# A change to a kernel

A Trainium2 kernel in raw Bass. Each change is traced through the code before it is run; then its result is given, and at the end why.

## The inputs

From the reference program:

~~~python
kernel_name = 'mk_vit_tower_cls_d2_tok_img512_r4_6244b1'
~~~

The reference program's inputs, by name, type and shape:

~~~text
x: float32 [32, 3, 64, 64]
cls_tok: float32 [1, 1, 128]
L0_tok_W: float32 [128, 768]
L0_tok_b: float32 [128]
L0_attn_wq: complex64 [8, 16, 16]
L0_attn_wk: complex64 [8, 16, 16]
L0_attn_wv: complex64 [8, 16, 16]
L0_attn_w1: complex64 [128, 128]
L0_attn_w2: complex64 [128, 128]
L0_attn_gn_scale: float32 [128]
L0_attn_gn_bias: float32 [128]
L0_ffn_gate_w: float32 [8, 128]
L0_ffn_gate_b: float32 [8]
L0_ffn_sw1: float32 [2, 512, 128]
L0_ffn_sb1: float32 [2, 512]
L0_ffn_sw2: float32 [2, 128, 512]
L0_ffn_sb2: float32 [2, 128]
L0_ffn_rw1: float32 [8, 512, 128]
L0_ffn_rb1: float32 [8, 512]
L0_ffn_rw2: float32 [8, 128, 512]
L0_ffn_rb2: float32 [8, 128]
L1_attn_w_qkv: float32 [128, 1536]
L1_attn_b_qkv: float32 [1536]
L1_attn_th1: float32 [8, 8]
L1_attn_th2: float32 [8, 8]
L1_attn_w_out: float32 [512, 128]
L1_attn_b_out: float32 [128]
L1_ffn_Wg: float32 [128, 32]
L1_ffn_W1: float32 [32, 128, 128]
L1_ffn_b1: float32 [32, 128]
L1_ffn_W2: float32 [32, 128, 128]
L1_ffn_b2: float32 [32, 128]
~~~

## The kernel

This version passes the check below. Parts that the changes do not touch are left out, as marked.

~~~python
from contextlib import ExitStack
import numpy as np
import concourse.bass as bass
from concourse import mybir
F32 = mybir.dt.float32
I32 = mybir.dt.int32
U32 = mybir.dt.uint32
F32R = mybir.dt.float32r
BF16 = mybir.dt.bfloat16
ALU = mybir.AluOpType
ACT = mybir.ActivationFunctionType
AX = mybir.AxisListType
B, S, D = 32, 17, 128
T = B * S
IMGS = 7
GT = IMGS * S
G = -(-T // GT)
KC = 6
H, E16 = 8, 16
EA, FF, FC = 10, 512, 4
NS = 2
ER = EA - NS
BS = 128
NB = (2 * T + ER * (BS - 1)) // BS
QUADS = NB // 4
REGION = 1024
REGION_BITS = 10
ROOMS = 64 * BS
RW = D + 4
SPARE = 16 * BS
RING = 3
WRING = 8
NX = 8
STEPS = 4
WIDE = FF + FC + FC * D
SHARED_BANKS = (6, 7, 6, 7, 6)
DH = 64
HALF = T // 2
NEAR = 2 * GT
PARTS = (slice(0, NEAR), slice(NEAR, T))
QK_BANKS = ((0, 1, 2, 3), (4, 5, 2, 3))
HC = 4
EM = 32
CAP = int(np.ceil(1.25 * 2 * T / EM))
PAIRS = EM // 2
ROOM = 64
TAKEN = 48
WHOLE = 112
WHOLE_LAST = 64
STRIDE = 1024
SPARE_ROOM = 5 * BS
PIECES = ((0, 2), (2, 8), (8, PAIRS))
LAST = G - 1
BY_POW = 2
FILLS = 17
ROUTER_BANK = (0, 1, 0, 1, 5)
TURN_BANK = (5, 0, 4, 0)
FILL_BANK = (7, None, 0, 2)
VG_BANKS = (5, 6, 7, 5, 6)
V_BANKS = (7, 6)
EPS = 1e-5
def rows(g):
    return min(GT, T - g * GT)
def cols(g):
    return slice(g * GT, g * GT + rows(g))
def build(nc, dram, out):
    with ExitStack() as ctx:
        def sb(name, shape, dt=F32):
            return ctx.enter_context(nc.sbuf_tensor(name, shape, dt))
        def sb_in(scope, name, shape, dt=F32):
            return scope.enter_context(nc.sbuf_tensor(name, shape, dt))
        def sem(name):
            return ctx.enter_context(nc.semaphore(name))
        ps = ctx.enter_context(nc.psum_tensor("ps", [128, 8, 512], F32))
        ident = sb("ident", [128, 128])
        gate_w = sb("gate_w", [128, ER])
        gate_b = sb("gate_b", [1, ER])
        iota = sb("iota", [GT, EM])
        route_c = sb("route_c", [GT, STEPS + ER * ER + NX])
        room_base = sb("room_base", [1, ER + EM], BF16)
        zeros = sb("zeros", [128, 5 * RW])
        eps_col = sb("eps_col", [GT, 1])
        warm = sb("warm", [1, 1])
        sb2_all = sb("sb2_all", [GT, NS, D])
        pair_ids = sb("pair_ids", [GT, 2 * G], I32)
        spare_row = sb("spare_row", [128, NB], U32)
        result_row = sb("result_row", [128, NB], U32)
        xm = sb("xm", [128, G, 2, RW])
        ln_std = sb("ln_std", [GT, G])
        ones_row = sb("ones_row", [NS, 128])
        b1_cols = sb("b1_cols", [128, NS * FC])
        b2_all = sb("b2_all", [128, ER, D])
        one = sb("one", [128, 1])
        filler = sb("filler", [128, 512], BF16)
        minus_half = sb("minus_half", [GT, 1])
        ln_var = sb("ln_var", [GT, G])
        w_qkv = sb("w_qkv", [128, 3 * H * DH])
        b_qk = sb("b_qk", [128, 8])
        b_v = sb("b_v", [GT, H * DH])
        th1 = sb("th1", [GT, H * H])
        th2 = sb("th2", [HC * S, 2, H])
        sel_m = sb("sel_m", [GT, S])
        w_out = sb("w_out", [128, 4, D])
        b_out = sb("b_out", [GT, D])
        block = sb("block", [GT, GT])
        block_scaled = sb("block_scaled", [GT, GT])
        router_w = sb("router_w", [128, EM])
        before = sb("before", [GT, GT], BF16)
        ones = sb("ones", [GT, GT], BF16)
        moe_b1 = sb("moe_b1", [128, EM])
        h = sb("h", [GT, G, D])
        xn = sb("xn", [GT, G, D])
        xT = sb("xT", [128, T])
        bn = sb("bn", [GT, G, 6])
        mv = sb("mv", [GT, G, 2])
        ln_rstd = sb("ln_rstd", [GT, G])
        top8 = sb("top8", [GT, G, 8])
        top_i = sb("top_i", [GT, G, 8], U32)
        first2 = sb("first2", [GT, G, 2, ER], BF16)
        either = sb("either", [GT, G, ER], BF16)
        room_of = sb("room_of", [GT, 4, ER])
        room = sb("room", [128, G, 2], U32)
        over = sb("over", [GT, ER, STEPS])
        n_blocks = sb("n_blocks", [GT, ER])
        n_before = sb("n_before", [GT, ER, ER])
        start_at = sb("start_at", [GT, ER])
        past = sb("past", [1, NX, ER - 1])
        past_room = sb("past_room", [1, NX, ER - 1])
        room_step = sb("room_step", [1, ER - 1])
        room_sum = sb("room_sum", [1, NX])
        block_of = sb("block_of", [1, NX], I32)
        room_at = sb("room_at", [1, NX], I32)
        top_e = sb("top_e", [GT, G, 8])
        e_sum = sb("e_sum", [GT, G])
        pair_w = sb("pair_w", [GT, G, 2])
        marks2 = sb("marks2", [GT, G, 2, EM], BF16)
        place_of = sb("place_of", [GT, 2, EM])
        slot_rank = sb("slot_rank", [GT, G, 2])
        first_slot = sb("first_slot", [GT, G, 2])
        own_slot = sb("own_slot", [GT, G, 2])
        slot = sb("slot", [128, G, 2], U32)
        gap = sb("gap", [GT, G, 2])
        gap_sum = sb("gap_sum", [GT, G])
        pair_w2 = sb("pair_w2", [GT, G, 2])
        carried = sb("carried", [GT, G])
        fallback = sb("fallback", [GT, G])
        kept = sb("kept", [GT, G])
        result_row2 = sb("result_row2", [128, PAIRS], U32)
        mix_w = sb("mix_w", [GT, H, H, S])
        mix2_w = sb("mix2_w", [HC * S, 2, H, S])
# ... lines 151 to 233 left out
        embed_done = sem("embed_done")
        xn_ready = sem("xn_ready")
        var_ready = sem("var_ready")
        rstd_ready = sem("rstd_ready")
# ... lines 238 to 313 left out
        proj1_done = sem("proj1_done")
        h_joined = sem("h_joined")
        h_biased = sem("h_biased")
        rooms2_zero = sem("rooms2_zero")
        rank2_done = sem("rank2_done")
        slot_ready = sem("slot_ready")
        gap_ready = sem("gap_ready")
        gap_exp = sem("gap_exp")
        scattered2 = sem("scattered2")
        x2_loaded = [sem(f"x2_loaded{p}") for p in range(len(PIECES))]
        x2_turned = sem("x2_turned")
# ... lines 325 to 336 left out
        rooms = nc.dram_tensor("rooms", (ROOMS, RW), F32).ap()
        rooms2 = nc.dram_tensor("rooms2", (EM * STRIDE, RW), F32).ap()
        o_rows = nc.dram_tensor("o_rows", (SPARE + 2 * T, D), F32).ap()
# ... lines 340 to 343 left out
        def whole(g):
            return WHOLE if g < LAST else WHOLE_LAST
        def pair_rows():
            return o_rows[SPARE:, :].rearrange("(t k) d -> t (k d)", k=2)
        def load_main(eng, tile, loaded_sem, g):
            n = whole(g)
            eng.dma_start(tile[0:n, g, :, :].rearrange("p k d -> p (k d)"),
                          pair_rows()[g * GT:g * GT + n]).then_inc(loaded_sem, 16)
        def load_rest(eng, tile, rest_sem):
            eng.dma_start(tile[WHOLE:GT, 0:LAST, :, :].rearrange("p g k d -> p g (k d)"),
                          pair_rows()[0:LAST * GT].rearrange("(g p) c -> p g c", p=GT)[WHOLE:GT]).then_inc(rest_sem, 16)
            eng.dma_start(tile[WHOLE_LAST:rows(LAST), LAST, :, :].rearrange("p k d -> p (k d)"),
                          pair_rows()[LAST * GT + WHOLE_LAST:T]).then_inc(rest_sem, 16)
        def here(eng, *names):
            for n in names:
                eng.wait_ge(loaded[n], landed[n])
        def halves(ap):
            return ap.rearrange("p (a n) -> p a n", a=2)
        @blk.sync
        def _(sp):
            def load(name, dst, src):
                sp.dma_start(dst, src).then_inc(loaded[name], 16)
# ... lines 366 to 418 left out
            for g in range(G):
                load_main(sp, o_tok, o_loaded[g], g)
            sp.wait_ge(xn_ready, 3 * G)
            load("m1", m1[:], dram["m1"])
            load("m2", m2[:], dram["m2"])
# ... lines 424 to 427 left out
            sp.wait_ge(xb2_zero, 1)
            sp.wait_ge(scattered2, 16 * 2 * G)
            for p, (first, past_) in enumerate(PIECES):
                for half in range(2):
# ... lines 432 to 444 left out
        def _(pool):
            def load(name, dst, src):
                pool.dma_start(dst, src).then_inc(loaded[name], 16)
# ... lines 448 to 463 left out
            def rstd(nth, groups=range(G)):
                for g in groups:
                    pool.wait_ge(var_ready, nth * G + g + 1)
                    nc.gpsimd.tensor_tensor(ln_rstd[:, g:g + 1], ln_var[:, g:g + 1], minus_half[:],
                                            ALU.pow).then_inc(rstd_ready, 1)
# ... lines 469 to 473 left out
            def gates(g):
                n = rows(g)
                pool.wait_ge(silu_ready, g + 1)
                nc.gpsimd.tensor_tensor(gate_s[0:n, g, :], gate[0:n, g, :], gn_scale[0:n, :],
                                        ALU.mult).then_inc(gates_ready, 1)
                nc.gpsimd.tensor_tensor(gate_o[0:n, g, :], gate[0:n, g, :], gn_bias[0:n, :],
                                        ALU.mult).then_inc(gates_ready, 1)
# ... lines 481 to 488 left out
            def spread_rows(b):
                pool.wait_ge(block_out, b + 1)
                nc.gpsimd.indirect_dma_start(
                    o_rows[:], bass.IndirectOffsetOnAxis(ap=result_row[:, b:b + 1], axis=0),
                    o_sb[:, b, :], None).then_inc(o_scattered, 16)
# ... lines 494 to 516 left out
            here(pool, "b_out")
            pool.wait_ge(xn_ready, 3 * G)
            nc.gpsimd.tensor_tensor(h[:], h[:], b_out[:].unsqueeze(1).to_broadcast([GT, G, D]), ALU.add).then_inc(h_biased, 1)
            def scatter2(g):
                n = rows(g)
                pool.wait_ge(slot_ready, g + 1)
                pool.wait_ge(xn_ready, 3 * G + g + 1)
                for k in range(2):
                    if k == 1:
                        pool.wait_ge(xm_ready, G + g + 1)
                    nc.gpsimd.indirect_dma_start(
                        rooms2[:], bass.IndirectOffsetOnAxis(ap=slot[:, g, k:k + 1], axis=0),
                        xm[:, g, k, :], None).then_inc(scattered2, 16)
            def spread_rows2(j):
                past_ = ROOM + TAKEN
                pool.wait_ge(o2_ready, j + 1)
                nc.gpsimd.indirect_dma_start(
                    o_rows[:], bass.IndirectOffsetOnAxis(ap=result_row2[0:past_, j:j + 1], axis=0),
                    o2_sb[0:past_, j, :], None).then_inc(o2_scattered, 16)
# ... lines 536 to 542 left out
        def _(act):
            def turn_out(layer, groups=range(G)):
                for g in groups:
                    act.wait_ge(xn_turned, layer * G + g + 1)
                    nc.scalar.copy(xT[:, cols(g)], ps[:, TURN_BANK[layer] + g % 2, 0:rows(g)]).then_inc(xT_ready, 1)
# ... lines 548 to 559 left out
            def values_out0(g):
                n = rows(g)
                act.wait_ge(vg_done, g + 1)
                nc.scalar.copy(vg[0:n, g, :], ps[0:n, VG_BANKS[g], 0:2 * D + E16]).then_inc(vg_out, 1)
                nc.scalar.activation(gate[0:n, g, :], ps[0:n, VG_BANKS[g], 2 * D:3 * D],
                                     ACT.Silu).then_inc(silu_ready, 1)
            def heads_out(g):
                if g >= 2:
                    act.wait_ge(yc_done, g - 1)
                act.wait_ge(y_done, g + 1)
                nc.scalar.copy(yT_raw[:, g % 2, :, 0:rows(g)],
                               ps[:, 4, 0:2 * GT].rearrange("p (j n) -> p j n", j=2)[:, :, 0:rows(g)]
                               ).then_inc(yT_out, 1)
            def squares(g):
                n = rows(g)
                act.wait_ge(yc_done, g + 1)
                nc.scalar.activation(sq[0:n, g % 2, :, 0:E16], ps[0:n, 5, 0:D].rearrange("p (h e) -> p h e", h=H), ACT.Square,
                                     scale=E16 ** -0.5).then_inc(sq_ready, 1)
            def head_root(g):
                n = rows(g)
                act.wait_ge(gn_inv_ready, g + 1)
                own = slice(g * H, (g + 1) * H)
                nc.scalar.activation(gn_rstd[0:n, own], gn_inv[0:n, own], ACT.Sqrt).then_inc(grstd_ready, 1)
            def z_out(g):
                act.wait_ge(z_turned, g + 1)
                nc.scalar.copy(zT[:, cols(g)], ps[:, 6, 0:rows(g)]).then_inc(zT_ready, 1)
            def deviation(g, nth=1):
                act.wait_ge(aggr_ready, nth * G + g + 1)
                nc.scalar.activation(ln_std[:, g:g + 1], mv[:, g, 1:2], ACT.Sqrt, bias=eps_col[:, 0:1]).then_inc(std_ready, 1)
            def second_copy(g, nth=1):
                act.wait_ge(xn_ready, nth * G + g + 1)
                act.wait_ge(ids_ready, 1)
                nc.scalar.copy(xm[0:rows(g), g, 1, 0:D], xm[0:rows(g), g, 0, 0:D]).then_inc(xm_ready, 1)
            def tokens_out(g):
                turn_out(1, range(g, g + 1))
# ... lines 595 to 655 left out
            def tokens2_out(g):
                turn_out(2, range(g, g + 1))
# ... lines 658 to 674 left out
            def probs_out(g):
                bank = 5 if g < LAST else 2
                act.wait_ge(p_turned, g + 1)
                nc.scalar.copy(pT[:, g % 2, :, 0:rows(g)],
                               ps[0:HC * S, bank, 0:256].rearrange("p (c n) -> p c n", c=2)[:, :, 0:rows(g)]
                               ).then_inc(pT_ready, 1)
            def exponents(g):
                n = rows(g)
                act.wait_ge(mix_read, g + 1)
                nc.scalar.activation(sm_e[0:n, g % 2], sm_e[0:n, g % 2], ACT.Exp).then_inc(sme_ready, 1)
            def attn_out(g, p):
                n = rows(g)
                act.wait_ge(attn_turned, 2 * g + p + 1)
                nc.scalar.copy(attnT[0:n, g % 2, p, :, 0:n],
                               ps[0:n, 4 + 3 * p, 0:4 * GT].rearrange("p (c n) -> p c n", c=4)[:, :, 0:n]
                               ).then_inc(attnT_ready, 1)
            def attended_out(g):
                act.wait_ge(pv_done, g + 1)
                nc.scalar.copy(aoT[:, g % 2, :, 0:rows(g)],
                               ps[:, 3, 0:4 * GT].rearrange("p (c n) -> p c n", c=4)[:, :, 0:rows(g)]
                               ).then_inc(ao_ready, 1)
            def deviation3(g):
                act.wait_ge(aggr_ready, 3 * G + g + 1)
                nc.scalar.activation(ln_std[:, g:g + 1], mv[:, g, 1:2], ACT.Sqrt, bias=eps_col[:, 0:1]).then_inc(std_ready, 1)
            def router_out(g):
                act.wait_ge(xn_turned, 3 * G + g + 1)
                nc.scalar.copy(xT[:, cols(g)], ps[:, ROUTER_BANK[g], 0:rows(g)]).then_inc(xT_ready, 1)
# ... lines 702 to 739 left out
            second_copy(4, 3)
            act.wait_ge(gap_ready, 1)
            nc.scalar.activation(gap[:], gap[:], ACT.Exp).then_inc(gap_exp, 1)
            here(act, "moe_b1")
            def rectified(j):
                act.wait_ge(up2_done, j + 1)
                for half in range(2):
                    e = 2 * j + half
                    at = 2 * ROOM * half + ROOM * half
                    nc.scalar.activation(hid2[:, e, :], ps[:, 2 + j % 2, at:at + ROOM],
                                         ACT.Relu, bias=moe_b1[:, e:e + 1]).then_inc(hid2_ready, 1)
# ... lines 751 to 762 left out
        def _(dve):
            steps = [0]
            def step(ins):
                steps[0] += 1
                ins.then_inc(dve_step, 1)
                dve.wait_ge(dve_step, steps[0])
            def stats(nth, g):
                dve.wait_ge(h_joined, nth * G + g + 1)
                nc.vector.bn_stats(bn[:, g, :], h[:, g, :]).then_inc(stats_ready, 1)
            def aggregate(nth, g):
                dve.wait_ge(stats_ready, nth * G + g + 1)
                nc.vector.bn_aggr(mv[:, g, :], bn[:, g, :]).then_inc(aggr_ready, 1)
            def variance(nth, g):
                dve.wait_ge(aggr_ready, nth * G + g + 1)
                nc.vector.tensor_scalar(ln_var[:, g:g + 1], mv[:, g, 1:2], EPS, None,
                                        ALU.add).then_inc(var_ready, 1)
            def normalise(nth, g):
                dve.wait_ge(rstd_ready, max(nth - 1, 0) * G + g + 1)
                nc.vector.tensor_scalar(xn[:, g, :], h[:, g, :], mv[:, g, 0:1], ln_rstd[:, g:g + 1],
                                        ALU.subtract, ALU.mult).then_inc(xn_ready, 1)
            def layernorm(nth, join):
                for t in range(G + 4):
                    if t < G:
                        join(t).then_inc(h_joined, 1)
                    for late, piece in ((1, stats), (2, aggregate), (3, variance), (4, normalise)):
                        if 0 <= t - late < G:
                            piece(nth, t - late)
            nc.vector.memset(filler[:], 1.0).then_inc(filler_ready, 1)
            dve.wait_ge(zeroed, 1)
            def embedded(g):
                dve.wait_ge(embed_done, g + 1)
                return nc.vector.tensor_copy(h[0:rows(g), g, :], ps[0:rows(g), g, 0:D])
# ... lines 795 to 816 left out
            def heads(ap):
                return ap.rearrange("p (h e) -> p h e", h=H)
# ... lines 819 to 828 left out
            def scale_heads(g):
                n = rows(g)
                dve.wait_ge(yc_gated, g + 1)
                dve.wait_ge(grstd_ready, g + 1)
                nc.vector.tensor_tensor(heads(z[0:n, g, :]), heads(z[0:n, g, :]),
                                        gn_rstd[0:n, g * H:(g + 1) * H].unsqueeze(2).to_broadcast([n, H, E16]),
                                        ALU.mult).then_inc(z_scaled, 1)
            def retained(g):
                n = rows(g)
                dve.wait_ge(ret_done, g + 1)
                nc.vector.tensor_tensor(h[0:n, g, :], ps[0:n, 7, 0:D], h[0:n, g, :], ALU.add).then_inc(h_joined, 1)
            def root_inverse(g, nth=1):
                dve.wait_ge(std_ready, g + 1)
                nc.vector.reciprocal(ln_rstd[:, g:g + 1], ln_std[:, g:g + 1]).then_inc(var_ready, 1)
            def normalised(g, nth=1):
                n = rows(g)
                dve.wait_ge(var_ready, nth * G + g + 1)
                nc.vector.tensor_scalar(xm[0:n, g, 0, 0:D], h[0:n, g, :], mv[0:n, g, 0:1], ln_rstd[0:n, g:g + 1],
                                        ALU.subtract, ALU.mult).then_inc(xn_ready, 1)
            def pick(g):
                n = rows(g)
                dve.wait_ge(logits_done, g + 1)
                own = ps[0:n, 2 + g % 2, 0:ER]
                step(nc.vector.max(top8[0:n, g, :], own))
                nc.vector.max_index(top_i[0:n, g, :], top8[0:n, g, :], own).then_inc(picks_ready, 1)
            def mark(g, count):
                n = rows(g)
                own = slice(g, g + count)
                shape = [n, count, 2, ER]
                dve.wait_ge(picks_ready, g + count)
                nc.vector.tensor_tensor(first2[0:n, own], iota[0:n, 0:ER].unsqueeze(1).unsqueeze(1).to_broadcast(shape),
                                        top_i[0:n, own, 0:2].unsqueeze(3).to_broadcast(shape),
                                        ALU.is_equal).then_inc(pick_marked, count)
                dve.wait_ge(pick_marked, g + count)
                nc.vector.tensor_tensor(either[0:n, own], first2[0:n, own, 0, :], first2[0:n, own, 1, :],
                                        ALU.add).then_inc(first2_ready, count)
            def place(g, count):
                n = rows(g)
                dve.wait_ge(room_done, g + count)
                at = ps[0:n, 4, 0:count * ER].rearrange("p (g e) -> p g e", e=ER).unsqueeze(2).to_broadcast([n, count, 2, ER])
                step(nc.vector.tensor_tensor(room_of[0:n, 0:2 * count].rearrange("p (g k) e -> p g k e", k=2),
                                             first2[0:n, g:g + count], at, ALU.mult))
                with nc.allow_low_precision(reason="whole numbers below 2**24"):
                    if g + count == G:
                        m = rows(LAST)
                        nc.vector.tensor_reduce(room[0:m, LAST, :], room_of[0:m, 2 * count - 2:2 * count],
                                                AX.X, ALU.add).then_inc(room_ready, 1)
                        count = count - 1
                    nc.vector.tensor_reduce(room[0:n, g:g + count, :].rearrange("p g k -> p (g k)"), room_of[0:n, 0:2 * count],
                                            AX.X, ALU.add).then_inc(room_ready, count)
            here(dve, "iota", "gate_w")
            decayed(0)
# ... lines 881 to 949 left out
            def turned_out(b):
                dve.wait_ge(xb_turned, b + 1)
                nc.vector.tensor_copy(xbT[:, b, :], ps[:, 2 + b % 2, 0:BS]).then_inc(xbT_ready, 1)
                nc.vector.tensor_tensor(result_row[:, b:b + 1], xb[:, b, D:D + 1].bitcast(U32), spare_row[:, b:b + 1], ALU.max)
            def shared_joined(g):
                n = rows(g)
                dve.wait_ge(shared_done, g + 1)
                nc.vector.tensor_tensor(h[0:n, g, :], ps[0:n, SHARED_BANKS[g], 0:D], h[0:n, g, :],
                                        ALU.add).then_inc(shared_added, 1)
# ... lines 959 to 987 left out
            def experts_joined(g):
                n = rows(g)
                dve.wait_ge(o_loaded[g], 16)
                dve.wait_ge(o_rest_loaded, 32)
                dve.wait_ge(shared_added, g + 1)
                nc.vector.scalar_tensor_tensor(h[0:n, g, :], o_tok[0:n, g, 0, :], pair_w[0:n, g, 0:1], h[0:n, g, :],
                                               ALU.mult, ALU.add).then_inc(first_added, 1)
            def pair_joined(g):
                n = rows(g)
                dve.wait_ge(first_added, g + 1)
                nc.vector.scalar_tensor_tensor(h[0:n, g, :], o_tok[0:n, g, 1, :], pair_w[0:n, g, 1:2],
                                               h[0:n, g, :], ALU.mult, ALU.add).then_inc(h_joined, 1)
            experts_joined(0)
            pair_joined(0)
# ... lines 1002 to 1015 left out
            def values_out(g):
                n = rows(g)
                dve.wait_ge(v_done, g + 1)
                nc.vector.tensor_tensor(v1[0:n, g, :], ps[0:n, V_BANKS[g % 2], :], b_v[0:n, :],
                                        ALU.add).then_inc(v_out, 1)
# ... lines 1021 to 1038 left out
            def weights_sum(g):
                n = rows(g)
                dve.wait_ge(sme_ready, g + 1)
                step(nc.vector.tensor_reduce(sm_sum[0:n, g % 2], sm_e[0:n, g % 2], AX.X, ALU.add))
            def weights_divided(g):
                n = rows(g)
                step(nc.vector.reciprocal(sm_sum[0:n, g % 2], sm_sum[0:n, g % 2]))
                nc.vector.tensor_tensor(sm_p[0:n, g % 2], sm_e[0:n, g % 2],
                                        sm_sum[0:n, g % 2].unsqueeze(2).to_broadcast([n, H, S]),
                                        ALU.mult).then_inc(smp_ready, 1)
            def attended(g):
                n = rows(g)
                if g == 0:
                    dve.wait_ge(h_biased, 1)
                dve.wait_ge(proj1_done, g + 1)
                nc.vector.tensor_tensor(h[0:n, g, :], ps[0:n, 6, 0:D], h[0:n, g, :],
                                        ALU.add).then_inc(h_joined, 1)
                stats(3, g)
            def masked(g, p):
# ... lines 1058 to 1068 left out
            def normalised3(g):
# ... lines 1070 to 1075 left out
                nc.vector.tensor_scalar(xm[0:n, g, 0, 0:D], h[0:n, g, :], mv[0:n, g, 0:1], ln_rstd[0:n, g:g + 1],
                                        ALU.subtract, ALU.mult).then_inc(xn_ready, 1)
            def pick2(g):
                n = rows(g)
                dve.wait_ge(logits_done, G + g + 1)
                own = ps[0:n, ROUTER_BANK[g], GT:GT + EM]
                step(nc.vector.max(top8[0:n, g, :], own))
                nc.vector.max_index(top_i[0:n, g, :], top8[0:n, g, :], own).then_inc(picks_ready, 1)
            def mark2(g):
                n = rows(g)
                shape = [n, 2, EM]
                dve.wait_ge(picks_ready, G + g + 1)
                nc.vector.tensor_tensor(marks2[0:n, g], iota[0:n].unsqueeze(1).to_broadcast(shape),
                                        top_i[0:n, g, 0:2].unsqueeze(2).to_broadcast(shape),
                                        ALU.is_equal).then_inc(pick_marked, 1)
# ... lines 1091 to 1158 left out
            nc.vector.tensor_tensor(gap[:], top8[:, :, 0:2], top8[:, :, 0:1].to_broadcast([GT, G, 2]),
                                    ALU.subtract).then_inc(gap_ready, 1)
            dve.wait_ge(gap_exp, 1)
            pair_shape = [GT, G, 2]
# ... lines 1163 to 1185 left out
            def pair_biased(j):
                dve.wait_ge(down2_done, j + 1)
                nc.vector.tensor_tensor(o2_sb[:, j, :], ps[:, 4 + j % 2, 0:D], moe_b2[:, j, :], ALU.add).then_inc(o2_ready, 1)
# ... lines 1189 to 1194 left out
            def first_pair(g):
                n = rows(g)
                dve.wait_ge(o2_loaded[g], 16)
                dve.wait_ge(o2_rest_loaded, 32)
                nc.vector.scalar_tensor_tensor(h[0:n, g, :], o2_tok[0:n, g, 0, :], pair_w2[0:n, g, 0:1], h[0:n, g, :],
                                               ALU.mult, ALU.add).then_inc(first_paired, 1)
# ... lines 1201 to 1209 left out
        def _(pe):
            def mm(out_, lhsT, rhs, first=True, last=True):
                return nc.tensor.matmul(out_, lhsT, rhs, start=first, stop=last)
            def turn(ready, base, src, turned, evacuated, after=False, bank=5, banks=2, groups=range(G), between=None,
                     fill_bank=None):
                for g in groups:
                    n = rows(g)
                    pe.wait_ge(ready, base[g])
                    if g >= banks or after:
                        pe.wait_ge(evacuated[0], evacuated[1] + max(g + 1 - banks, 0))
                    nc.tensor.transpose(ps[0:src.shape[2], bank + g % banks, 0:n], src[0:n, g, :],
                                        ident[0:n, 0:n]).then_inc(turned, 1)
                    if between is not None and g >= 1:
                        between(g - 1)
                    if fill_bank is not None and g < G - 1:
                        fill(2, fill_bank)
            def turn_tokens(layer, groups=range(G), between=None):
                turn(xn_ready, [layer * G + g + 1 for g in range(G)], xn, xn_turned, (xT_ready, layer * G),
                     bank=TURN_BANK[layer], banks=2, groups=groups, between=between, fill_bank=FILL_BANK[layer])
            def fill(count, bank):
                for _ in range(count):
                    mm(ps[:, bank, :], filler[:, 0:128], filler[:])
            pe.wait_ge(filler_ready, 1)
            fill(6, 7)
            here(pe, "patch_w")
            for c in range(KC - 1):
                pe.wait_ge(patches_loaded[c], 16)
                for g in range(G):
                    mm(ps[0:rows(g), g, 0:D], patchesT[:, c, cols(g)], patch_w[:, c, :], c == 0, False)
            here(pe, "embed_ind", "embed_rows")
            pe.wait_ge(patches_loaded[KC - 1], 16)
            for g in range(G):
                n = rows(g)
                mm(ps[0:n, g, 0:D], patchesT[:, KC - 1, cols(g)], patch_w[:, KC - 1, :], False, False)
                mm(ps[0:n, g, 0:D], embed_ind[:, 0:n], embed_rows[:], False, True).then_inc(embed_done, 1)
            here(pe, "ident")
            fill(4, 7)
            turn_tokens(0)
            here(pe, "w_proj")
            pe.wait_ge(xT_ready, G)
            for u in range(6):
                if u >= 2:
                    pe.wait_ge(q_out if u % 2 else proj_out, u // 2)
                for a in range(2):
                    last = mm(ps[:, 2 * (u % 2) + a, 0:HALF], w_proj[:, u, :], xT[:, a * HALF:(a + 1) * HALF])
                last.then_inc(proj_done, 1)
            here(pe, "w_vg")
            def values_gates(g):
                if g >= 3:
                    pe.wait_ge(silu_ready, g - 2)
                mm(ps[0:rows(g), VG_BANKS[g], 0:3 * D], xT[:, cols(g)], w_vg[:]).then_inc(vg_done, 1)
            def scores(g):
                n = rows(g)
                for r in range(4):
                    own = slice(32 * r, 32 * r + 32)
                    if g >= 1:
                        pe.wait_ge(s_out, 4 * (g - 1) + r + 1)
                    for j in range(2):
                        dst = ps[0:n, r, 0:4 * GT].rearrange("p (j a n) -> p j a n", j=2, a=2)[:, j, :, 0:n]
                        last = mm(dst, kT[own, j, cols(g)], qT0[own, j, :, cols(g)])
                    last.then_inc(s_done, 1)
            def retain(g):
                n = rows(g)
                pe.wait_ge(vg_out, g + 1)
                pe.wait_ge(s_out, 4 * g + 4)
                if g >= 1:
                    pe.wait_ge(yT_out, g)
                for j in range(2):
                    for a in range(2):
                        for r in range(4):
                            at = a * D + (4 * j + r) * E16
                            last = mm(ps[32 * r:32 * r + 32, 4, j * GT:j * GT + n],
                                      vg[0:n, g, at:at + 32], sd[0:n, g % 2, r, j, a, 0:n], a == 0, a == 1)
                last.then_inc(y_done, 1)
            def centre(g):
                n = rows(g)
                pe.wait_ge(yT_out, g + 1)
                if g == 0:
                    here(pe, "centre_w")
                    pe.wait_ge(silu_ready, 4)
                else:
                    pe.wait_ge(yc_gated, g)
                for j in range(2):
                    last = mm(ps[0:n, 5, j * (D // 2):(j + 1) * (D // 2)], yT_raw[:, g % 2, j, 0:n], centre_w[:])
                last.then_inc(yc_done, 1)
            def turn_z(g):
                n = rows(g)
                pe.wait_ge(gates_ready, 2 * g + 2)
                if g == 0:
                    pe.wait_ge(silu_ready, G)
                else:
                    pe.wait_ge(zT_ready, g)
                mm(ps[0:D, 6, 0:n], gate_o[0:n, g, :], ident[0:n, 0:n], True, False)
                pe.wait_ge(z_scaled, g + 1)
                mm(ps[0:D, 6, 0:n], z[0:n, g, :], ident[0:n, 0:n], False, True).then_inc(z_turned, 1)
            def turn_x(g):
                n = rows(g)
                pe.wait_ge(xn_ready, G + g + 1)
                if g >= 2:
                    pe.wait_ge(xT_ready, G + g - 1)
                elif g == 0:
                    pe.wait_ge(s_out, 4 * G)
                nc.tensor.transpose(ps[0:D, g % 2, 0:n], xm[0:n, g, 0, 0:D], ident[0:n, 0:n]).then_inc(xn_turned, 1)
            def retention_out(g):
                n = rows(g)
                pe.wait_ge(zT_ready, g + 1)
                if g == 0:
                    here(pe, "w_ret_out")
                else:
                    pe.wait_ge(h_joined, G + g)
                mm(ps[0:n, 7, 0:D], zT[:, cols(g)], w_ret_out[:]).then_inc(ret_done, 1)
            def first_logits(g):
                if g >= 2:
                    pe.wait_ge(picks_ready, g - 1)
                dst = ps[0:rows(g), 2 + g % 2, 0:ER]
                mm(dst, ones_row[0:1, 0:rows(g)], gate_b[:], True, False)
                pe.wait_ge(xT_ready, G + g + 1)
                mm(dst, xT[:, cols(g)], gate_w[:], False, True).then_inc(logits_done, 1)
            def rooms_of(g, count):
                n = rows(g)
                pe.wait_ge(yT_out, G)
                if g >= 1:
                    pe.wait_ge(room_ready, g)
                pe.wait_ge(first2_ready, g + count)
                for own in range(g, g + count):
                    dst = ps[0:n, 4, (own - g) * ER:(own - g + 1) * ER]
                    mm(dst, ones[0:1, 0:n], room_base[:, 0:ER], True, False)
                    for f in range(own):
                        mm(dst, ones[:, 0:n], either[:, f, :], False, False)
                    last = mm(dst, before[0:n, 0:n], either[0:n, own, :], False, True)
                last.then_inc(room_done, count)
            def counts():
                for f in range(G):
                    n = rows(f)
                    last = mm(ps[0:GT, 5, 0:ER], ones[0:n, :], either[0:n, f, :], f == 0, f == G - 1)
                last.then_inc(counts_done, 1)
            values_gates(0)
            pe.wait_ge(proj_out, 3)
            pe.wait_ge(q_out, 3)
            scores(0)
            values_gates(1)
            values_gates(2)
            scores(1)
            values_gates(3)
            retain(0)
            scores(2)
            values_gates(4)
            retain(1)
            centre(0)
            scores(3)
            retain(2)
            centre(1)
            scores(4)
            retain(3)
            turn_z(0)
            centre(2)
            retention_out(0)
            retain(4)
            turn_z(1)
            centre(3)
            retention_out(1)
            turn_z(2)
            centre(4)
            here(pe, "gate_w", "gate_b", "before", "ones", "room_base")
            pe.wait_ge(zeroed, 1)
            turn_x(0)
            retention_out(2)
            turn_z(3)
            first_logits(0)
            retention_out(3)
            turn_x(1)
            turn_z(4)
            first_logits(1)
            retention_out(4)
            turn_x(2)
            rooms_of(0, 1)
            first_logits(2)
            turn_x(3)
            rooms_of(1, 2)
            first_logits(3)
            turn_x(4)
            first_logits(4)
            def shared_up(e, c):
                if e or c >= 2:
                    pe.wait_ge(hid_ready, e * FC + (c - 1))
                for a in range(2):
                    last = mm(ps[:, 2 * (c % 2) + a, 0:HALF], w1_s[:, e, c * 128:(c + 1) * 128],
                              xT[:, a * HALF:(a + 1) * HALF])
                last.then_inc(up_done, 1)
            def shared_down(g, experts=range(NS)):
                n = rows(g)
                dst = ps[0:n, SHARED_BANKS[g], 0:D]
                if g >= 2:
                    pe.wait_ge(shared_added, g - 1)
                for e in experts:
                    pe.wait_ge(hid_ready, FC * (e + 1))
                    for c in range(FC):
                        last = mm(dst, hid_s[:, e, c, cols(g)], w2_s[:, e, c, :], e == 0 and c == 0,
                                  e == NS - 1 and c == FC - 1)
                if NS - 1 in experts:
                    last.then_inc(shared_done, 1)
            def turn_block(b):
                pe.wait_ge(xb_loaded[b % ER], 16 * (b // ER + 1))
                if b >= 2:
                    pe.wait_ge(xbT_ready, b - 1)
                nc.tensor.transpose(ps[:, 2 + b % 2, 0:BS], xb[:, b, 0:D], ident[:]).then_inc(xb_turned, 1)
            def block_ups(b):
                pe.wait_ge(xbT_ready, b + 1)
                pe.wait_ge(w_landed[b % WRING], 16 * (b // WRING + 1))
                if b >= 2:
                    pe.wait_ge(block_hid, FC * (b - 1))
                for c in range(FC):
                    last = mm(ps[:, b % 2, c * BS:(c + 1) * BS],
                              w_ring[:, b % WRING, c * 128:(c + 1) * 128],
                              xbT[:, b, :])
                last.then_inc(block_up, 1)
            def block_downs(b):
                pe.wait_ge(block_hid, FC * (b + 1))
                if b >= 2:
                    pe.wait_ge(block_out, b - 1)
                for c in range(FC):
                    last = mm(ps[:, 4 + b % 2, 0:D], hid_b[:, b % RING, c, :],
                              w_ring[:, b % WRING, FF + FC + c * D:FF + FC + (c + 1) * D], c == 0, c == FC - 1)
                last.then_inc(block_down, 1)
            pe.wait_ge(xT_ready, 2 * G)
            pe.wait_ge(shared_loaded, 32)
            shared_up(0, 0)
            rooms_of(3, 2)
            counts()
            for c in range(1, FC):
                shared_up(0, c)
            for c in range(FC):
                shared_up(1, c)
            shared_down(0, (0,))
            pe.wait_ge(hid_ready, NS * FC)
            pe.wait_ge(tables_ready, 1)
            turn_block(0)
            turn_block(1)
            shared_down(0, (1,))
            turn_block(2)
            block_ups(0)
            for b in range(NB):
                if b + 1 < NB:
                    block_ups(b + 1)
                if b + 3 < NB:
                    turn_block(b + 3)
                block_downs(b)
            for g in range(1, G):
                shared_down(g)
            def values(g):
                if g >= 2:
                    pe.wait_ge(v_out, g - 1)
                mm(ps[0:rows(g), V_BANKS[g % 2], :], xT[:, cols(g)], w_qkv[:, 2 * H * DH:]).then_inc(v_done, 1)
            def turn_xn(g):
                turn(xn_ready, [2 * G + f + 1 for f in range(G)], xn, xn_turned, (xT_ready, 2 * G),
                     bank=TURN_BANK[2], groups=(g,))
            def queries_keys(part, units):
                own = PARTS[part]
                for u in units:
                    if 8 * part + u >= 4:
                        pe.wait_ge(qk_out, 8 * part + u - 3)
                    col = u // 2 if u % 2 == 0 else 4 + u // 2
                    mm(ps[:, QK_BANKS[part][u % 4], 0:own.stop - own.start], w_qkv[:, col * 128:(col + 1) * 128],
                       xT[:, own]).then_inc(qk_done, 1)
            here(pe, "w_qkv", "w_out")
            turn_xn(0)
            pe.wait_ge(shared_added, G)
            pe.wait_ge(xT_ready, 2 * G + 1)
            values(0)
            turn_xn(1)
            pe.wait_ge(xT_ready, 2 * G + 2)
            queries_keys(0, (0, 1))
            turn_xn(2)
            queries_keys(0, (2, 3))
            values(1)
            queries_keys(0, (4,))
            turn_xn(3)
            queries_keys(0, (5, 6, 7))
            turn_xn(4)
            values(2)
            pe.wait_ge(xT_ready, 3 * G)
            queries_keys(1, range(4))
            def dots(g):
                n = rows(g)
                if g >= 1:
                    pe.wait_ge(dots_out, 2 * g)
                for c in range(4):
                    for p in range(2):
                        last = mm(ps[0:n, p, c * GT:c * GT + n], k1T[64 * p:64 * p + 64, c, cols(g)],
                                  qT[64 * p:64 * p + 64, c, cols(g)])
                        if c == 3:
                            last.then_inc(dots_done, 1)
            def mix(g):
                n = rows(g)
                pe.wait_ge(dots_out, 2 * g + 2)
                if g >= 1:
                    pe.wait_ge(mix_read, g)
                for hh in range(H):
                    last = mm(ps[0:n, 2, 0:H * S], dots_m[0:n, g % 2, hh % 2, hh // 2, 0:n],
                              mix_w[0:n, hh].rearrange("p g m -> p (g m)"), hh == 0, hh == H - 1)
                last.then_inc(mix_done, 1)
            def turn_probs(g):
                n = rows(g)
                bank = 5 if g < LAST else 2
                pe.wait_ge(smp_ready, g + 1)
                if 1 <= g < LAST:
                    pe.wait_ge(attn_ready, 2 * g)
                flat = sm_p[0:n, g % 2].rearrange("p h m -> p (h m)")
                for c in range(2):
                    last = nc.tensor.transpose(ps[0:HC * S, bank, c * 128:c * 128 + n],
                                               flat[:, c * HC * S:(c + 1) * HC * S], ident[0:n, 0:n])
                last.then_inc(p_turned, 1)
            def mix2(g):
                n = rows(g)
                bank = 5 if g < LAST else 2
                pe.wait_ge(pT_ready, g + 1)
                for c in range(2):
                    last = mm(ps[0:n, bank, 0:H * S], pT[:, g % 2, c, 0:n],
                              mix2_w[:, c].rearrange("p h m -> p (h m)"), c == 0, c == 1)
                last.then_inc(mix2_done, 1)
            def turn_attn(g, p):
                n = rows(g)
                pe.wait_ge(attn_ready, 2 * g + p + 1)
                if g >= 1:
                    pe.wait_ge(attnT_ready, 2 * g + p - 1)
                elif p == 0:
                    pe.wait_ge(v_out, G)
                for i in range(4):
                    last = nc.tensor.transpose(ps[0:n, 4 + 3 * p, i * GT:i * GT + n],
                                               attn[0:n, g % 2, 4 * p + i, 0:n], ident[0:n, 0:n])
                last.then_inc(attn_turned, 1)
            def attend(g):
                n = rows(g)
                pe.wait_ge(attnT_ready, 2 * g + 2)
                if g >= 1:
                    pe.wait_ge(ao_ready, g)
                for hh in range(H):
                    last = mm(ps[64 * (hh % 2):64 * (hh % 2) + 64, 3, (hh // 2) * GT:(hh // 2) * GT + n],
                              v1[0:n, g, hh * DH:(hh + 1) * DH], attnT[0:n, g % 2, hh // 4, hh % 4, 0:n])
                last.then_inc(pv_done, 1)
            def project(g):
                n = rows(g)
                pe.wait_ge(ao_ready, g + 1)
                if g >= 1:
                    pe.wait_ge(h_joined, 3 * G + g)
                for c in range(4):
                    last = mm(ps[0:n, 6, 0:D], aoT[:, g % 2, c, 0:n], w_out[:, c, :], c == 0, c == 3)
                last.then_inc(proj1_done, 1)
            def router_turn(g):
                n = rows(g)
                pe.wait_ge(xn_ready, 3 * G + g + 1)
                if g < 2:
                    pe.wait_ge(dots_out, 2 * G)
                elif g < LAST:
                    pe.wait_ge(slot_ready, g - 1)
                else:
                    pe.wait_ge(attn_ready, 2 * LAST)
                nc.tensor.transpose(ps[0:D, ROUTER_BANK[g], 0:n], xm[0:n, g, 0, 0:D], ident[0:n, 0:n]).then_inc(xn_turned, 1)
            def router_logits(g):
                if g == 0:
                    here(pe, "router_w")
                pe.wait_ge(xT_ready, 3 * G + g + 1)
                mm(ps[0:rows(g), ROUTER_BANK[g], GT:GT + EM], xT[:, cols(g)], router_w[:]).then_inc(logits_done, 1)
            def slot_ranks(g):
                n = rows(g)
                dst = ps[0:n, ROUTER_BANK[g], GT + EM:GT + 2 * EM]
                pe.wait_ge(picks_ready, G + g + 1)
                mm(dst, ones[0:1, 0:n], room_base[:, ER:], True, False)
                for f in range(g):
                    for k in range(2):
                        mm(dst, ones[:, 0:n], marks2[:, f, k, :], False, False)
                pe.wait_ge(pick_marked, G + g + 1)
                for k in range(2):
                    last = mm(dst, before[0:n, 0:n], marks2[0:n, g, k, :], False, k == 1)
                last.then_inc(rank2_done, 1)
            pe.wait_ge(qk_out, 8)
            dots(0)
            queries_keys(1, range(4, 8))
            dots(1)
            pe.wait_ge(qk_out, 16)
            pe.wait_ge(mixw_ready, 2)
            mix(0)
            values(3)
            values(4)
            mix(1)
            turn_probs(0)
            dots(2)
            mix2(0)
            mix(2)
            turn_probs(1)
            turn_attn(0, 0)
            turn_attn(0, 1)
            dots(3)
            mix2(1)
            attend(0)
            mix(3)
            turn_probs(2)
            project(0)
            turn_attn(1, 0)
            turn_attn(1, 1)
            dots(4)
            mix2(2)
            attend(1)
            mix(4)
            router_turn(0)
            project(1)
            turn_attn(2, 0)
            router_logits(0)
            turn_probs(3)
            turn_attn(2, 1)
            mix2(3)
            slot_ranks(0)
            attend(2)
            turn_attn(3, 0)
            turn_probs(4)
            project(2)
            router_turn(1)
            turn_attn(3, 1)
            router_logits(1)
            mix2(4)
            attend(3)
            router_turn(2)
            slot_ranks(1)
            turn_attn(4, 0)
            router_logits(2)
            turn_attn(4, 1)
            project(3)
            attend(4)
            slot_ranks(2)
            project(4)
            router_turn(3)
            router_logits(3)
            slot_ranks(3)
            router_turn(4)
            router_logits(4)
            slot_ranks(4)
            here(pe, "m1", "m2")
            pe.wait_ge(h_joined, 4 * G)
            fill(FILLS, 6)
            def pair_turned(j):
                for p, (first, past_) in enumerate(PIECES):
                    if j == first:
                        pe.wait_ge(x2_loaded[p], 32)
                if j >= 2:
                    pe.wait_ge(x2T_ready, j - 1)
                nc.tensor.transpose(ps[:, j % 2, 0:2 * ROOM], xb2[:, j, 0:D], ident[:]).then_inc(x2_turned, 1)
            def pair_up(j):
                pe.wait_ge(x2T_ready, j + 1)
                if j >= 2:
                    pe.wait_ge(hid2_ready, 2 * (j - 1))
                for half in range(2):
                    last = mm(ps[:, 2 + j % 2, 2 * ROOM * half:2 * ROOM * (half + 1)], m1[:, 2 * j + half, :], x2T[:, j, :])
                last.then_inc(up2_done, 1)
            def pair_down(j):
                pe.wait_ge(hid2_ready, 2 * (j + 1))
                if j >= 2:
                    pe.wait_ge(o2_ready, j - 1)
                for half in range(2):
                    last = mm(ps[ROOM * half:ROOM * (half + 1), 4 + j % 2, 0:D], hid2[:, 2 * j + half, :], m2[:, 2 * j + half, :])
                last.then_inc(down2_done, 1)
            pair_turned(0)
            pair_turned(1)
            pair_up(0)
            for j in range(PAIRS):
                if j + 2 < PAIRS:
                    pair_turned(j + 2)
                if j + 1 < PAIRS:
                    pair_up(j + 1)
                pair_down(j)
def lay_out(i):
    f = np.float32
    a = {}
    x = i["x"].reshape(B, 3, 4, 16, 4, 16).transpose(1, 3, 5, 0, 2, 4).reshape(3 * 256, B, 16)
    xp = np.zeros((3 * 256, B, S), f)
    xp[:, :, 1:] = x
    a["patchesT"] = xp.reshape(KC, 128, T).transpose(1, 0, 2)
    a["patch_w"] = i["L0_tok_W"].T.reshape(KC, 128, D).transpose(1, 0, 2)
    a["embed_rows"] = np.stack([i["L0_tok_b"], i["cls_tok"].reshape(D)])
    is_cls = (np.arange(GT) % S == 0)
    a["embed_ind"] = np.stack([~is_cls, is_cls]).astype(f)
    a["ident"] = np.eye(128, dtype=f)
    def parts(w):
        return w.view(f).reshape(*w.shape, 2)
    wq, wk, wv = (parts(i["L0_attn_" + n]) for n in ("wq", "wk", "wv"))
    proj = np.zeros((128, 3, 2, 4, 2, E16), f)
    vgw = np.zeros((128, 3, H, E16), f)
    for hh in range(H):
        r = slice(hh * E16, (hh + 1) * E16)
        for p in range(2):
            proj[r, 0, hh // 4, hh % 4, p] = wk[hh, :, :, p]
            proj[r, 1, hh // 4, hh % 4, p] = wq[hh, :, :, p]
            proj[r, 2, hh // 4, hh % 4, p] = wq[hh, :, :, 1 - p]
            vgw[r, p, hh] = wv[hh, :, :, p]
    vgw[:, 2] = parts(i["L0_attn_w1"])[:, :, 0].reshape(128, H, E16)
    a["w_proj"] = proj.reshape(128, 6, 128)
    a["w_vg"] = vgw.reshape(128, 3 * D)
    a["w_ret_out"] = parts(i["L0_attn_w2"])[:, :, 0]
    a["sign"] = np.where(np.arange(128) % 32 < E16, 1, -1).astype(f)[:, None]
    a["gn_scale"], a["gn_bias"] = i["L0_attn_gn_scale"], i["L0_attn_gn_bias"]
    gammas = (1.0 - np.exp(np.linspace(np.log(1.0 / 512.0), np.log(1.0 / 32.0), H))).astype(f)
    at = np.arange(GT)
    same = at[:, None] // S == at[None, :] // S
    late = at[None, :] - at[:, None]
    dec = [np.where(same & (late >= 0), g.astype(np.float64) ** np.maximum(late, 0), 0.0) for g in gammas]
    a["decay"] = np.stack(dec).astype(f).reshape(2, 4, GT, GT).transpose(2, 1, 0, 3)
    centre = np.zeros((4, 2, E16, 4, E16), f)
    for r in range(4):
        centre[r, 0, :, r] = np.eye(E16, dtype=f) - f(1.0 / E16)
    a["centre_w"] = centre.reshape(128, D // 2)
    a["gate_w"] = i["L0_ffn_gate_w"].T
    a["gate_b"] = i["L0_ffn_gate_b"][None]
    less = np.arange(ER)[None, :] < np.arange(ER)[:, None]
    a["route_c"] = np.broadcast_to(np.concatenate(
        [BS * np.arange(1, STEPS + 1), less.reshape(-1), BS * np.arange(1, NX + 1)]).astype(f), (GT, STEPS + ER * ER + NX))
    a["room_base"] = np.concatenate([REGION * np.arange(ER), STRIDE * np.arange(EM)]).astype(f)[None]
    a["pair_ids"] = np.ascontiguousarray(
        (SPARE + np.arange(2)[None, None, :] + 2 * (GT * np.arange(G)[None, :, None] + at[:, None, None])).astype(np.int32).reshape(
            GT, 2 * G))
    last = np.arange(128)[:, None] >= np.repeat([rows(g) for g in range(G)], 2)[None]
    spare = np.zeros((128, 2 * G), np.uint32)
    spare[last] = np.arange(last.sum())
    a["room"] = spare + np.uint32(SPARE_ROOM)
    a["slot"] = spare + np.uint32(SPARE_ROOM)
    a["spare_row"] = (np.arange(128)[:, None] + BS * np.arange(NB)[None]).astype(np.uint32)
    a["iota"] = np.broadcast_to(np.arange(EM, dtype=f), (GT, EM))
    a["w1_s"] = i["L0_ffn_sw1"].transpose(2, 0, 1)
    a["w2_s"] = i["L0_ffn_sw2"].reshape(NS, D, FC, 128).transpose(3, 0, 2, 1)
    a["b1_cols"] = i["L0_ffn_sb1"].reshape(NS * FC, 128).T
    a["w_routed"] = np.concatenate(
        [i["L0_ffn_rw1"].transpose(2, 0, 1), i["L0_ffn_rb1"].reshape(ER, FC, 128).transpose(2, 0, 1),
         i["L0_ffn_rw2"].reshape(ER, D, FC, 128).transpose(3, 0, 2, 1).reshape(128, ER, FC * D)], axis=2)
    a["b2_all"] = i["L0_ffn_rb2"].reshape(ER * D)
    a["sb2_all"] = i["L0_ffn_sb2"].reshape(-1)
    a["w_qkv"] = i["L1_attn_w_qkv"]
# ... lines 1744 to 1760 left out
def kernel(**inputs):
# ... lines 1762 to 1765 left out
    dram = {k: nc.dram_tensor("in_" + k, v.shape, mybir.dt.from_np(v.dtype), kind="ExternalInput").ap()
            for k, v in arrays.items()}
    out = nc.dram_tensor("out_h", (T, D), F32, kind="ExternalOutput").ap()
# ... lines 1769 to 1772 left out
~~~

## The check

Each version is built for the chip and then run in the instruction-level simulator with its race detector on. The run must end, and the outputs must be finite and agree with the reference within bounds. A version can fail by a data race, a semaphore race, a deadlock, NaN or inf, wrong values, a read of memory that it has not written, or a refusal by the build. The simulator fills memory that was never written with NaN and refuses most reads of bytes that still belong to an earlier tile.

## Change 1, to the kernel above

~~~diff
--- before.py
+++ after.py
@@ -52,7 +52,9 @@
 PIECES = ((0, 2), (2, 8), (8, PAIRS))
 LAST = G - 1
 BY_POW = 2
-FILLS = 17
+TAIL_FILLS = (3, 1, 2, 2, 1)
+ROUTER_FILLS = (1, 2)
+SORT_FILLS = (4, 5, 9)
 ROUTER_BANK = (0, 1, 0, 1, 5)
 TURN_BANK = (5, 0, 4, 0)
 FILL_BANK = (7, None, 0, 2)
@@ -1304,11 +1306,12 @@
                 mm(ps[0:D, 6, 0:n], z[0:n, g, :], ident[0:n, 0:n], False, True).then_inc(z_turned, 1)
             def turn_x(g):
                 n = rows(g)
-                pe.wait_ge(xn_ready, G + g + 1)
                 if g >= 2:
                     pe.wait_ge(xT_ready, G + g - 1)
                 elif g == 0:
                     pe.wait_ge(s_out, 4 * G)
+                fill(TAIL_FILLS[g], g % 2)
+                pe.wait_ge(xn_ready, G + g + 1)
                 nc.tensor.transpose(ps[0:D, g % 2, 0:n], xm[0:n, g, 0, 0:D], ident[0:n, 0:n]).then_inc(xn_turned, 1)
             def retention_out(g):
                 n = rows(g)
@@ -1330,6 +1333,8 @@
                 pe.wait_ge(yT_out, G)
                 if g >= 1:
                     pe.wait_ge(room_ready, g)
+                if g == 1:
+                    fill(3, 4)
                 pe.wait_ge(first2_ready, g + count)
                 for own in range(g, g + count):
                     dst = ps[0:n, 4, (own - g) * ER:(own - g + 1) * ER]
@@ -1472,11 +1477,14 @@
                     mm(ps[:, QK_BANKS[part][u % 4], 0:own.stop - own.start], w_qkv[:, col * 128:(col + 1) * 128],
                        xT[:, own]).then_inc(qk_done, 1)
             here(pe, "w_qkv", "w_out")
+            fill(12, 0)
             turn_xn(0)
+            fill(2, 0)
             pe.wait_ge(shared_added, G)
             pe.wait_ge(xT_ready, 2 * G + 1)
             values(0)
             turn_xn(1)
+            fill(2, 0)
             pe.wait_ge(xT_ready, 2 * G + 2)
             queries_keys(0, (0, 1))
             turn_xn(2)
@@ -1637,15 +1645,23 @@
             attend(4)
             slot_ranks(2)
             project(4)
+            fill(1, 7)
             router_turn(3)
+            fill(ROUTER_FILLS[0], 7)
             router_logits(3)
+            fill(ROUTER_FILLS[1], 7)
             slot_ranks(3)
             router_turn(4)
+            fill(ROUTER_FILLS[0], 7)
             router_logits(4)
+            fill(ROUTER_FILLS[1], 7)
             slot_ranks(4)
             here(pe, "m1", "m2")
-            pe.wait_ge(h_joined, 4 * G)
-            fill(FILLS, 6)
+            fill(SORT_FILLS[0], 7)
+            pe.wait_ge(gap_ready, 1)
+            fill(SORT_FILLS[1], 7)
+            pe.wait_ge(scattered2, 16 * 2 * G)
+            fill(SORT_FILLS[2], 7)
             def pair_turned(j):
                 for p, (first, past_) in enumerate(PIECES):
                     if j == first:
~~~

### Trace

**Step 1. The diff, hunk by hunk.**
- Constants: `FILLS` goes; `TAIL_FILLS`, `ROUTER_FILLS`, `SORT_FILLS` come.
- `turn_x`: the `xn_ready` wait moves below the bank waits, and `fill(TAIL_FILLS[g], g % 2)` writes banks 0 and 1.
- `rooms_of`: for g == 1, `fill(3, 4)` writes bank 4.
- Before `turn_xn(0)`, after it and after `turn_xn(1)`: fills of 12, 2 and 2 in bank 0.
- Router tail: fills of 1, 1, 2, 1, 2 in bank 7.
- Sort tail: the wait `h_joined >= 4*G` and the fill of bank 6 go; fills of 4, 5, 9 in bank 7 come, with new waits on `gap_ready` and `scattered2`.

**Step 2. What a fill touches.** `mm(ps[:, bank, :], filler[:, 0:128], filler[:])` has start and stop set, reads bf16 `filler` and writes 128 partitions by 512 fp32, exactly one 2 KiB bank. `filler` is written by the memset that increments `filler_ready`, which PE waited for before its first fill. Stationary is 128 columns, moving 512: legal. The result is never wanted, so the danger is another engine still reading the bank, or a live PE result there. The Trainium skill's PSUM page says two engines on one bank and quadrant collide without arbitration, so each fill needs the bank's last reader finished. Matmuls complete in program order, so PE against itself is ordered, different row tiles in one bank apart; a fill takes all 128 rows.

**Step 3. `turn_x`.** T = 544, GT = 119, G = 5. Which readers use banks 0 and 1 here? The scores, read under `s_out`, and the transposes, copied by `turn_out(1, ...)` from `TURN_BANK[1] + g % 2` = 0 or 1.
- g = 0: `pe.wait_ge(s_out, 4 * G)` = 20, every score quarter, precedes `fill(3, 0)`. `decayed` is partly left out, but `scores` already relies on one count per quarter, and 20 is the full total of 5 × 4.
- g = 1: no bank wait of its own; `fill(1, 1)`. The last reader of bank 1 is the score quarter r = 1, covered by the 20 that PE already waited for in `turn_x(0)`. No transpose has used bank 1 yet.
- g = 2: `xT_ready >= 6`, the copy of group 0 out of bank 0, precedes `fill(2, 0)`.
- g = 4: `xT_ready >= 8`, copies through group 2, precedes `fill(1, 0)`. Group 3 may still be being copied, but from bank 1.

Does the moved wait lose anything? `xn_ready >= G + g + 1` still stands directly before the transpose that reads `xm`. `first_logits` uses banks 2 and 3, so no live logits are overwritten. After g = 4, `shared_up` starts only after `xT_ready >= 2 * G`.

**Step 4. `rooms_of(1, 2)`.** Bank 4 held the heads; `pe.wait_ge(yT_out, G)` covers all five ACT copies. It then held the rooms of group 0. Can DVE still be reading them? `room_ready >= 1` is raised in `place(0, 1)` by the reduce, and the only PSUM read there is the multiply inside `step(...)`, which is completed by `dve.wait_ge(dve_step, ...)` before the reduce issues. So bank 4 is idle at `fill(3, 4)`. Each group's first matmul afterwards has start set: own = 1 writes columns 0:8, own = 2 columns 8:16, and each accumulation is finished before the next opens. The 128.0 values left by the fill lie under those starts or in columns `place` does not read (its reach is `count * ER` = 16). `rooms_of(3, 2)` takes no fill.

**Step 5. Bank 0 before layer 1's projections.** NB = (1088 + 1016) // 128 = 16. `block_ups(14)` is the last user of bank 0, `block_ups(15)` of bank 1. Are their hidden outputs read by then? `block_downs(15)` waits for `block_hid >= 4 * 16` = 64, the whole total, before its matmuls, and PE issues that earlier than `fill(12, 0)`. `shared_up`'s use of bank 0 was closed by `hid_ready >= 8`. After it, `shared_down` writes 6 and 7, `turn_xn` writes 4 and 5, `values(0)` writes 7. No live result is in bank 0 until `queries_keys(0, (0, 1))`, which comes after the third fill and starts with start set. The next reads of bank 0 wait for `qk_done`. Closed.

**Step 6. Bank 7 in the router tail.** Users of bank 7 in this layer: `values` for even g, and `turn_attn(g, 1)`, whose bank is 4 + 3 = 7. The values were all read before the first `turn_attn` (`v_out >= G`). The last attention read is `attn_out(4, 1)`, raising `attnT_ready` to 10. `attend(4)` waits for `2 * 4 + 2` = 10 and stands before `project(4)` and `fill(1, 7)`. The shared outputs in bank 7 were waited for through `shared_added >= G`. Nothing afterwards writes bank 7 for use: `project` uses 6, the router 0, 1 and 5, pairs 0 to 5.

Do the fills between `router_logits` and `slot_ranks` break anything? They clear bits in bank 7 only; logits and ranks live in bank 1 or 5. Harmless.

**Step 7. The removed `h_joined >= 4 * G`.** It guarded bank 6 against `attended(4)`'s read, for the old fill. Is bank 6 written later? `pair_turned` writes 0 and 1, `pair_up` 2 and 3, `pair_down` 4 and 5. No write of bank 6 remains, so the read of `ps[0:n, 6, 0:D]` needs no guard.

Does the old wait also carry bank 0, 1, 2, 3 or 5 safety? PE's new `scattered2 >= 160` requires all ten scatters; each scatter waits for `slot_ready >= g + 1`, thus ranks of all five groups were read (`place2` is partly left out, but `router_turn` already leans on `slot_ready` for bank reuse). `pick2`'s reads precede on DVE: `max_index` feeds `picks_ready`, which `slot_ranks` waits for. Bank 3 is closed by `ao_ready` in `project(4)`. Bank 4 is closed by `attnT_ready`. Bank 2's last probability reads feed `attn_ready >= 2 * g + p + 1` in `turn_attn(4, ...)`. Closed.

**Step 8. Can the new waits hang?** `gap_ready` gets one increment, from DVE's `gap` subtract, whose data is `top8`. PE has by then issued everything through `slot_ranks(4)`, so DVE's waits on ranks and logits can be met. Could DVE need `x2_turned` before that subtract? The evacuation into `x2T` is in unprinted lines (`slots_in` partly left out); the printed order places `pair_biased`, its companion, after the gap work. No printed line makes the gap depend on a pair transpose.

`scattered2`: 2 × 5 DMAs × 16 = 160, equal to the wait and to SP's own. Pool's scatters need `slot_ready`, `xn_ready` and `xm_ready`; ACT runs `second_copy(4, 3)` before its gap wait. None needs a PE instruction beyond the new waits. As 160 is the complete total, no partial completion of mixed DMAs can satisfy it early.

**Step 9. Names.** `FILLS` has no printed use left. The tuples have indices 0–4, 0–1 and 0–2, all within length.

**Step 10. Forecast.** No fault was found. The riskiest new access is `fill(3, 4)` in `rooms_of`, closed by `room_ready >= 1` behind the `step` wait; next is the PE wait on `gap_ready`, resting on DVE's printed order. The version should pass.

Verdict before the run: it passes the check (chance of passing: 91 in 100).

### Result

The version passed the check. It also gave the right result on a Trainium2 chip.

## Why change 1 passed

A near version failed with a semaphore race:

~~~text
SemaphoreRace: PE (I-3084) waits for semaphore $228 scattered2 >= 128, which can be met by Pool (I-510) (incremented it to 16), Pool (I-514) (incremented it to 32), Pool (I-519) (incremented it to 48), Pool (I-523) (incremented it to 64), Pool (I-528) (incremented it to 80), Pool (I-532) (incremented it to 96), Pool (I-537) (incremented it to 112), Pool (I-541) (incremented it to 128) and also by Pool (I-519) (incremented it to 48), Pool (I-523) (incremented it to 64), Pool (I-528) (incremented it to 80), Pool (I-532) (incremented it to 96), Pool (I-537) (incremented it to 112), Pool (I-541) (incremented it to 128), Pool (I-546) (incremented it to 144), Pool (I-550) (incremented it to 160):  [cut]
~~~

From that version to this one:

~~~diff
--- before.py
+++ after.py
@@ -55,5 +55,5 @@
 TAIL_FILLS = (3, 1, 2, 2, 1)
 ROUTER_FILLS = (1, 2)
-SORT_FILLS = ((0, 5), (2 * G - 2, 4), (2 * G, 9))
+SORT_FILLS = (4, 5, 9)
 ROUTER_BANK = (0, 1, 0, 1, 5)
 TURN_BANK = (5, 0, 4, 0)
@@ -1658,8 +1658,9 @@
             slot_ranks(4)
             here(pe, "m1", "m2")
-            for rows_gone, count in SORT_FILLS:
-                if rows_gone:
-                    pe.wait_ge(scattered2, 16 * rows_gone)
-                fill(count, 7)
+            fill(SORT_FILLS[0], 7)
+            pe.wait_ge(gap_ready, 1)
+            fill(SORT_FILLS[1], 7)
+            pe.wait_ge(scattered2, 16 * 2 * G)
+            fill(SORT_FILLS[2], 7)
             def pair_turned(j):
                 for p, (first, past_) in enumerate(PIECES):
~~~

The easiest place to break was PE's new wait on `scattered2`. Pool's `scatter2` issues 2 × 5 = 10 indirect DMAs that all raise that one semaphore by 16, with no printed wait between them for an earlier one's completion. The line that keeps it right is `pe.wait_ge(scattered2, 16 * 2 * G)`: 160 is the whole total, so only all ten increments can meet it.

The near version's tuple entry `(2 * G - 2, 4)` made PE wait for 16 × 8 = 128. The message lists two sets of eight Pool increments that meet it: I-510 to I-541, and I-519 to I-550, which leaves out I-510 and I-514. The passing version replaces that middle wait with `pe.wait_ge(gap_ready, 1)`, raised once in the printed code. The rule is in the message; the Trainium skill's DMA page supports it: DMAs in flight that share a semaphore can fill a partial count.

The fills are safe because their banks are drained: `s_out` at 20 and `xT_ready` for banks 0 and 1, `room_ready` behind `step` for bank 4, `block_hid` at 64 for bank 0, `attnT_ready` at 10 for bank 7. The dropped `h_joined` wait guarded bank 6, which no later printed matmul writes.

The trace in hindsight. The forecast was right. Step 8 decided it: 2 × 5 × 16 = 160 is the complete total, so no partial count can meet the wait; the near version's 128 shows the case it excludes. Step 10 named `fill(3, 4)` and the `gap_ready` wait as the riskiest additions; the run shows the `scattered2` threshold was where a neighbour failed. Step 3 rested partly on `decayed`, step 7 on `place2` and the unprinted mask lines, and step 8 on the unprinted `x2T` evacuation order. The pass settles the doubt over a hang on `gap_ready`, and the chip run gave right results.

To carry over. When a wait is added on a semaphore shared by several DMAs in flight, compare its threshold with the sum of all increments that can have been issued by then: anything below it can be met by different subsets, unless each increment that the wait does not count is ordered after the wait or after the increments that it counts.
